# Quantised matmul attention and sparsemax-routed LoRA layer with tanh-gated residuals

A Trainium2 kernel in raw Bass, and a series of changes to it. Each change is traced through the code, then its result is given.

The kernel handles eight 128-row tiles of `x` in two batches. Each tile is normalised, quantised to uint8 and multiplied by the rounded context of its batch, and column and row sums supply the zero-point corrections. The result is normalised again and multiplied by weights split into high and low parts, with a routed low-rank term added into the same PSUM banks. Context chunks and weights stream through the six slots of `ring`; ScalarE, VectorE and GpSimd round, convert and split them while the tensor engine multiplies. All ordering between engines is by explicit semaphores, most of whose counts stand for items, tiles or halves.

## The inputs

The reference program's inputs, by name, type and shape:

~~~text
x: float32 [2, 512, 1024]
ctx_4096: float32 [2, 1024, 1024]
g_xattn: float32 [1]
g_ffn: float32 [1]
L0_xattn_x1_scale: float32 [1]
L0_xattn_x1_zp: float32 [1]
L0_xattn_x2_scale: float32 [1]
L0_xattn_x2_zp: float32 [1]
L0_ffn_W_base: float32 [1024, 1024]
L0_ffn_b_base: float32 [1024]
L0_ffn_W_router: float32 [8, 1024]
L0_ffn_b_router: float32 [8]
L0_ffn_lora_A: float32 [8, 1024, 16]
L0_ffn_lora_B: float32 [8, 16, 1024]
~~~

## The kernel

This version passes the check below.

~~~python
import concourse.bass as bass
from concourse import mybir
from contextlib import ExitStack
FP32 = mybir.dt.float32
FP32R = mybir.dt.float32r
FP16 = mybir.dt.float16
UINT8 = mybir.dt.uint8
INT32 = mybir.dt.int32
ALU = mybir.AluOpType
ACT = mybir.ActivationFunctionType
AX = mybir.AxisListType
P = 128
HALF = 512
EPS = 1e-5
MID = 128.0
N_SCALARS = 6
RING = 6
def flamingo_layer(nc, x, ctx, scalars, weights, b_base, lora_b, out):
    B, S, D = x.shape
    KC = D // P
    TILES = B * S // P
    TPB = S // P
    NH = D // HALF
    WC = weights.shape[1]
    ARW = WC - D
    ER = lora_b.shape[0]
    E = ARW - ER
    R = ER // E
    WIDE = 400
    CUTS = [0, WC - 2 * WIDE, WC - WIDE, WC]
    G = len(CUTS) - 1
    FIRST, SECOND, THIRD = range(G)
    HWT_AT = HALF - P
    assert CUTS[1] <= HWT_AT and ARW < CUTS[1]
    def group_cols(g):
        at = max(CUTS[g], ARW)
        return slice(at - ARW, CUTS[g + 1] - ARW), slice(at - CUTS[g], CUTS[g + 1] - CUTS[g])
    x_rows = x.rearrange("b (t p) d -> p (b t) d", p=P)
    out_rows = out.rearrange("b (t p) d -> p (b t) d", p=P)
    ctx_rows = ctx.rearrange("b (k p) n -> p b k n", p=P)
    w_rows = weights.rearrange("(k p) c -> p k c", p=P)
    KP = KC // 2
    items = [("ctx", b, k) for b in range(B) for k in range(KC)]
    items += [("w", g, kp) for g in (FIRST, SECOND) for kp in range(KP)]
    items += [("lb", 0, 0)] + [("w", THIRD, kp) for kp in range(KP)]
    FIRST_W = B * KC
    N_W = len(items) - FIRST_W
    BY_VECTOR = KP + 2
    with ExitStack() as stack:
        def sb(name, shape, dt):
            return stack.enter_context(nc.sbuf_tensor(name, shape, dt))
        def pb(name, shape, dt):
            return stack.enter_context(nc.psum_tensor(name, shape, dt))
        def sem(name):
            return stack.enter_context(nc.semaphore(name))
        xs = sb("xs", [P, TILES, D], FP32)
        ring = sb("ring", [P, RING, D], FP32)
        ctx_u8 = sb("ctx_u8", [P, 2, D], UINT8)
        ctxq = sb("ctxq", [P, B, KC, D], FP16)
        q_u8 = sb("q_u8", [P, 2, D], UINT8)
        q_16 = sb("q_16", [P, 2, D], FP16)
        qT = sb("qT", [P, 2, KC, P], FP16)
        col_term = sb("col_term", [P, B, D], FP32)
        w_hi = sb("w_hi", [P, KC, WC], FP32R)
        w_lo = sb("w_lo", [P, KC, WC], FP32R)
        lb_hi = sb("lb_hi", [P, D], FP32R)
        lb_lo = sb("lb_lo", [P, D], FP32R)
        xT_hi = sb("xT_hi", [P, 2, KC, P], FP32R)
        xT_lo = sb("xT_lo", [P, 2, KC, P], FP32R)
        hwT_hi = sb("hwT_hi", [P, P], FP32R)
        hwT_lo = sb("hwT_lo", [P, P], FP32R)
        late = ctxq[:, 0, :, :].rearrange("p k n -> p (k n)").bitcast(FP32)
        xn = late[:, 0:2 * D].rearrange("p (i d) -> p i d", i=2)
        bias = late[:, 2 * D:3 * D]
        hw = late[:, 3 * D:3 * D + ER]
        ident16 = sb("ident16", [P, P], FP16)
        ident32 = sb("ident32", [P, P], FP32)
        ones16 = sb("ones16", [P, P], FP16)
        sc = sb("sc", [P, N_SCALARS + E], FP32)
        cc = sb("cc", [P, 12], FP32)
        th = sb("th", [P, 2], FP32)
        inv_k = sb("inv_k", [P, E], FP32)
        ones_e = sb("ones_e", [P, E], FP32)
        rowsum = sb("rowsum", [P, TILES], FP32)
        row_term = sb("row_term", [P, TILES], FP32)
        stats = sb("stats", [P, 2, NH, 6], FP32)
        mv = sb("mv", [P, 2, 2], FP32)
        var_e = sb("var_e", [P, 1], FP32)
        rs = sb("rs", [P, 1], FP32)
        sd = sb("sd", [P, 1], FP32)
        qa = sb("qa", [P, 2], FP32)
        qm = sb("qm", [P, 2], FP32)
        stats2 = sb("stats2", [P, 2, NH, 6], FP32)
        mv2 = sb("mv2", [P, 2, 2], FP32)
        var2 = sb("var2", [P, 2], FP32)
        rs2 = sb("rs2", [P, 2], FP32)
        minus_half = sb("minus_half", [P, 2], FP32)
        lg = sb("lg", [P, E], FP32)
        lg_sorted = sb("lg_sorted", [P, E], FP32)
        cum = sb("cum", [P, E], FP32)
        cand = sb("cand", [P, E], FP32)
        tau = sb("tau", [P, 1], FP32)
        ew = sb("ew", [P, E], FP32)
        S1, Z1, S2, Z2 = (sc[:, i:i + 1] for i in range(4))
        b_router = sc[:, N_SCALARS:N_SCALARS + E]
        INV1, INV2, NZS1, C, D1, D2, CD1, CD2, NKZ1, SS = (cc[:, i:i + 1] for i in range(10))
        TX, TF = th[:, 0:1], th[:, 1:2]
        acc = [[pb(f"acc{s}{n}", [P, HALF], FP32) for n in range(G)] for s in range(2)]
        xbank = [pb(f"xbank{n}", [P, HALF], FP32) for n in range(NH)]
        qbank = acc[0][2][:, :].bitcast(FP16).rearrange("p (k c) -> p k c", c=P)
        def first_bank(t):
            bank = acc[t % 2][FIRST]
            return bank[:, 0:ER], bank[:, ER:ARW], bank[:, HWT_AT:HWT_AT + P]
        small_in = sem("small_in")
        x_in = [sem(f"x_in{t}") for t in range(TILES)]
        ring_in = [sem(f"ring_in{s}") for s in range(RING)]
        tanh_ready = sem("tanh_ready")
        consts_ready = sem("consts_ready")
        ident_zero = sem("ident_zero")
        ident_ready = sem("ident_ready")
        bias_ready = sem("bias_ready")
        vec = sem("vec")
        ctx_rounded = [sem("ctx_rounded0"), sem("ctx_rounded1")]
        ctx_ready = sem("ctx_ready")
        q_rounded = sem("q_rounded")
        q16_ready = sem("q16_ready")
        q_turned = sem("q_turned")
        qT_ready = sem("qT_ready")
        attn_half = sem("attn_half")
        added = sem("added")
        colsum_done = sem("colsum_done")
        col_ready = sem("col_ready")
        w_hi_done = sem("w_hi_done")
        w_lo_done = [sem("w_lo_done_v"), sem("w_lo_done_g")]
        moments = sem("moments")
        q_scale = sem("q_scale")
        rows_ready = sem("rows_ready")
        moments2 = sem("moments2")
        rs2_ready = sem("rs2_ready")
        gp = sem("gp")
        xn_ready = sem("xn_ready")
        biased = sem("biased")
        x_turned = sem("x_turned")
        xT_hi_done = sem("xT_hi_done")
        xT_lo_done = sem("xT_lo_done")
        first_done = sem("first_done")
        hw_ready = sem("hw_ready")
        hw_turned = sem("hw_turned")
        hwT_hi_done = sem("hwT_hi_done")
        hwT_lo_done = sem("hwT_lo_done")
        layer_part = sem("layer_part")
        stored = sem("stored")
        block = stack.enter_context(nc.Block())
        def ring_ready(eng, i):
            eng.wait_ge(ring_in[i % RING], 16 * (i // RING + 1))
        def low_ready(eng, i):
            n = i - FIRST_W + 1
            eng.wait_ge(w_lo_done[0], min(n, BY_VECTOR))
            if n > BY_VECTOR:
                eng.wait_ge(w_lo_done[1], n - BY_VECTOR)
        def ring_part(i):
            kind, g, _ = items[i]
            slot = ring[:, i % RING, :]
            if kind == "w":
                width = CUTS[g + 1] - CUTS[g]
                return slot[:, 0:2 * width].rearrange("p (k c) -> p k c", c=width)
            return slot
        def split_out(i):
            kind, g, kp = items[i]
            if kind == "lb":
                return lb_hi[:, :], lb_lo[:, :]
            at = (slice(None), slice(2 * kp, 2 * kp + 2), slice(CUTS[g], CUTS[g + 1]))
            return w_hi[at], w_lo[at]
        LB_ITEM = FIRST_W + 2 * KP
        def w_item(g, kp):
            return FIRST_W + g * KP + kp + (g == THIRD)
        X_AFTER = {2: 2, 4: 3, KC: 4, KC + 1: 5, KC + 5: 6, KC + 7: 7}
        @block.sync
        def _(sp):
            sp.dma_start(sc[:, :], scalars).then_inc(small_in, 16)
            for t in range(2):
                sp.dma_start(xs[:, t, :], x_rows[:, t, :]).then_inc(x_in[t], 16)
            for i, (kind, a, b) in enumerate(items):
                j = i - RING
                if j >= FIRST_W:
                    low_ready(sp, j)
                elif j >= 0:
                    sp.wait_ge(ctx_rounded[j // KC], j % KC + 1)
                if kind == "ctx":
                    src = ctx_rows[:, a, b, :]
                elif kind == "lb":
                    src = lora_b
                else:
                    src = w_rows[:, 2 * b:2 * b + 2, CUTS[a]:CUTS[a + 1]]
                sp.dma_start(ring_part(i), src).then_inc(ring_in[i % RING], 16)
                if i in X_AFTER:
                    t = X_AFTER[i]
                    sp.dma_start(xs[:, t, :], x_rows[:, t, :]).then_inc(x_in[t], 16)
                if i == FIRST_W + KP:
                    sp.wait_ge(attn_half, NH * TPB)
                    sp.dma_start(bias[:, :], b_base.partition_broadcast(P)).then_inc(small_in, 16)
            (c1, _), (c2, _), (c3, _) = (group_cols(g) for g in range(G))
            early, late_cols = slice(c1.start, c2.stop), c3
            for t in range(TILES):
                for cols, n in ((early, 2), (late_cols, 3)):
                    sp.wait_ge(added, NH * TILES + G * t + n)
                    sp.dma_start(out_rows[:, t, cols], xs[:, t, cols]).then_inc(stored, 16)
            sp.wait_ge(stored, 16 * TILES * 2)
        @block.gpsimd
        def _(pool):
            pool.memset(ident16[:, :], 0.0).then_inc(ident_zero, 1)
            pool.memset(ident32[:, :], 0.0).then_inc(ident_zero, 1)
            pool.memset(ones16[:, :], 1.0).then_inc(ident_ready, 1)
            pool.wait_ge(ident_zero, 2)
            for m in (ident16, ident32):
                pool.affine_select(out=m[:, :], in_=m[:, :], compare_op=ALU.not_equal, fill=1.0, base=0,
                                   pattern=[[-1, P]], channel_multiplier=1).then_inc(ident_ready, 1)
            pool.memset(minus_half[:, :], -0.5).then_inc(gp, 1)
            step = [1]
            def then_wait(ins):
                step[0] += 1
                ins.then_inc(gp, 1)
                pool.wait_ge(gp, step[0])
            def q_scales(t):
                i = slice(t % 2, t % 2 + 1)
                pool.wait_ge(moments, t + 1)
                then_wait(pool.tensor_scalar(var_e[:, :], mv[:, t % 2, 1:2], 1.0, EPS, ALU.mult, ALU.add))
                then_wait(pool.tensor_tensor(rs[:, :], var_e[:, :], minus_half[:, 0:1], ALU.pow))
                if t >= 2:
                    pool.wait_ge(q_rounded, t - 1)
                pool.tensor_scalar(qa[:, i], rs[:, :], INV1, 1.0, ALU.mult, ALU.mult)
                then_wait(pool.tensor_tensor(sd[:, :], var_e[:, :], rs[:, :], ALU.mult))
                pool.tensor_scalar(qm[:, i], sd[:, :], NZS1, mv[:, t % 2, 0:1], ALU.mult, ALU.add).then_inc(q_scale, 1)
            def ctx_to_16(b, k):
                pool.wait_ge(ctx_rounded[b], k + 1)
                pool.tensor_scalar(ctxq[:, b, k, :], ctx_u8[:, k % 2, :], 1.0, -MID, ALU.mult, ALU.add)\
                    .then_inc(ctx_ready, 1)
            def rsqrt2(t):
                i = slice(t % 2, t % 2 + 1)
                pool.wait_ge(moments2, t + 1)
                then_wait(pool.tensor_scalar(var2[:, i], mv2[:, t % 2, 1:2], 1.0, EPS, ALU.mult, ALU.add))
                pool.tensor_tensor(rs2[:, i], var2[:, i], minus_half[:, 0:1], ALU.pow).then_inc(rs2_ready, 1)
            def add_bias(t):
                pool.wait_ge(xn_ready, t + 1)
                pool.tensor_tensor(xs[:, t, :], xs[:, t, :], bias[:, :], ALU.add).then_inc(biased, 1)
            def low_part(i):
                pool.wait_ge(w_hi_done, i - FIRST_W + 1)
                hi, lo = split_out(i)
                pool.tensor_tensor(lo, ring_part(i), hi.bitcast(FP32), ALU.subtract).then_inc(w_lo_done[1], 1)
            pool.wait_ge(consts_ready, 1)
            q_scales(0)
            q_scales(1)
            for k in range(3):
                ctx_to_16(0, k)
            q_scales(2)
            for k in range(3, 5):
                ctx_to_16(0, k)
            q_scales(3)
            for k in range(5, KC):
                ctx_to_16(0, k)
            ctx_to_16(1, 0)
            q_scales(4)
            ctx_to_16(1, 1)
            q_scales(5)
            ctx_to_16(1, 2)
            rsqrt2(0)
            rsqrt2(1)
            for k in range(3, 6):
                ctx_to_16(1, k)
            q_scales(6)
            ctx_to_16(1, 6)
            q_scales(7)
            ctx_to_16(1, 7)
            for i in range(FIRST_W + BY_VECTOR, len(items)):
                low_part(i)
            pool.wait_ge(bias_ready, 1)
            for t in range(2):
                add_bias(t)
            for t in range(2, TILES):
                rsqrt2(t)
                add_bias(t)
        @block.scalar
        def _(act):
            act.wait_ge(small_in, 16)
            act.activation(th[:, :], sc[:, 4:6], ACT.Tanh).then_inc(tanh_ready, 1)
            def q_to_16(t):
                act.wait_ge(q_rounded, t + 1)
                if t >= 2:
                    act.wait_ge(q_turned, t - 1)
                act.activation(q_16[:, t % 2, :], q_u8[:, t % 2, :], ACT.Copy,
                               accum_out=rowsum[:, t:t + 1]).then_inc(q16_ready, 1)
            def q_out(t):
                act.wait_ge(q_turned, t + 1)
                if t >= 2:
                    act.wait_ge(attn_half, NH * (t - 1))
                act.activation(qT[:, t % 2, :, :], qbank[:, :, :], ACT.Copy, bias=-MID).then_inc(qT_ready, 1)
            def col_out(b):
                act.wait_ge(colsum_done, b + 1)
                for n in range(NH):
                    act.activation(col_term[:, b, n * HALF:(n + 1) * HALF], xbank[n][:, :], ACT.Copy, scale=CD1)\
                       .then_inc(col_ready, 1)
            def round_ctx(b, k):
                i = b * KC + k
                ring_ready(act, i)
                act.wait_ge(ctx_ready, i - 1)
                act.activation(ctx_u8[:, k % 2, :], ring_part(i), ACT.Identity, bias=Z2, scale=INV2)\
                   .then_inc(ctx_rounded[b], 1)
            def high_part(i):
                hi, _ = split_out(i)
                ring_ready(act, i)
                act.activation(hi, ring_part(i), ACT.Copy).then_inc(w_hi_done, 1)
            act.wait_ge(consts_ready, 1)
            for t in range(2):
                q_to_16(t)
                q_out(t)
            q_to_16(2)
            q_to_16(3)
            col_out(0)
            q_out(2)
            q_out(3)
            for k in range(3):
                round_ctx(1, k)
            q_to_16(4)
            q_out(4)
            round_ctx(1, 3)
            q_to_16(5)
            q_out(5)
            for k in range(4, KC):
                round_ctx(1, k)
            q_to_16(6)
            q_to_16(7)
            col_out(1)
            q_out(6)
            for i in range(FIRST_W, FIRST_W + 2):
                high_part(i)
            q_out(7)
            high_part(FIRST_W + 2)
            def xT_high(t):
                for n in range(NH):
                    act.wait_ge(x_turned, NH * t + n + 1)
                    act.activation(xT_hi[:, t % 2, n * 4:(n + 1) * 4, :],
                                   xbank[n][:, :].rearrange("p (k c) -> p k c", c=P), ACT.Copy)\
                       .then_inc(xT_hi_done, 1)
            def hwT_high(t):
                act.wait_ge(hw_turned, t + 1)
                act.activation(hwT_hi[:, :], first_bank(t)[2], ACT.Copy).then_inc(hwT_hi_done, 1)
            xT_high(0)
            for i in range(FIRST_W + 3, len(items)):
                high_part(i)
            for t in range(TILES):
                hwT_high(t)
                if t + 1 < TILES:
                    xT_high(t + 1)
        @block.vector
        def _(dve):
            step = [0]
            def then_wait(ins):
                step[0] += 1
                ins.then_inc(vec, 1)
                dve.wait_ge(vec, step[0])
            for e in range(E):
                dve.memset(inv_k[:, e:e + 1], 1.0 / (e + 1))
            dve.memset(ones_e[:, :], 1.0)
            dve.wait_ge(small_in, 16)
            dve.wait_ge(tanh_ready, 1)
            dve.reciprocal(INV1, S1)
            dve.reciprocal(INV2, S2)
            dve.scalar_tensor_tensor(NZS1, Z1, -1.0, S1, ALU.mult, ALU.mult)
            dve.tensor_scalar(D1, Z1, -1.0, MID, ALU.mult, ALU.add)
            dve.tensor_scalar(D2, Z2, -1.0, MID, ALU.mult, ALU.add)
            dve.tensor_scalar(NKZ1, Z1, -float(D), None, ALU.mult)
            then_wait(dve.tensor_tensor(SS, S1, S2, ALU.mult))
            then_wait(dve.tensor_tensor(C, SS, TX, ALU.mult))
            dve.tensor_tensor(CD1, C, D1, ALU.mult)
            then_wait(dve.tensor_tensor(CD2, C, D2, ALU.mult))
            dve.tensor_copy(tau[:, :], CD2).then_inc(consts_ready, 1)
            def tile_moments(t):
                dve.wait_ge(x_in[t], 16)
                if t >= 2:
                    dve.wait_ge(q_scale, t - 1)
                for n in range(NH):
                    ins = dve.bn_stats(stats[:, t % 2, n, :], xs[:, t, n * HALF:(n + 1) * HALF])
                then_wait(ins)
                dve.bn_aggr(mv[:, t % 2, :], stats[:, t % 2, :, :].rearrange("p n s -> p (n s)")).then_inc(moments, 1)
            def quantise(t):
                dve.wait_ge(q_scale, t + 1)
                if t >= 2:
                    dve.wait_ge(q16_ready, t - 1)
                dve.tensor_scalar(q_u8[:, t % 2, :], xs[:, t, :], qm[:, t % 2:t % 2 + 1], qa[:, t % 2:t % 2 + 1],
                                  ALU.subtract, ALU.mult).then_inc(q_rounded, 1)
            def round_ctx(k):
                ring_ready(dve, k)
                if k >= 2:
                    dve.wait_ge(ctx_ready, k - 1)
                dve.tensor_scalar(ctx_u8[:, k % 2, :], ring_part(k), INV2, Z2, ALU.mult, ALU.add)\
                   .then_inc(ctx_rounded[0], 1)
            def add_attention(t):
                for n in range(NH):
                    cols = slice(n * HALF, (n + 1) * HALF)
                    dve.wait_ge(attn_half, NH * t + n + 1)
                    dve.scalar_tensor_tensor(xs[:, t, cols], acc[t % 2][n][:, :], C, xs[:, t, cols],
                                             ALU.mult, ALU.add).then_inc(added, 1)
            def row_terms(b):
                ts = slice(b * TPB, (b + 1) * TPB)
                dve.wait_ge(q16_ready, (b + 1) * TPB)
                dve.tensor_scalar(row_term[:, ts], rowsum[:, ts], NKZ1, CD2, ALU.add, ALU.mult).then_inc(rows_ready, 1)
            def norm_moments(t):
                b = t // TPB
                dve.wait_ge(col_ready, NH * (b + 1))
                dve.wait_ge(rows_ready, b + 1)
                dve.wait_ge(added, NH * (t + 1))
                then_wait(dve.scalar_tensor_tensor(xs[:, t, :], xs[:, t, :], row_term[:, t:t + 1],
                                                   col_term[:, b, :], ALU.add, ALU.add))
                for n in range(NH):
                    ins = dve.bn_stats(stats2[:, t % 2, n, :], xs[:, t, n * HALF:(n + 1) * HALF])
                then_wait(ins)
                dve.bn_aggr(mv2[:, t % 2, :], stats2[:, t % 2, :, :].rearrange("p n s -> p (n s)")).then_inc(moments2, 1)
            def normalise(t):
                dve.wait_ge(rs2_ready, t + 1)
                if t >= 2:
                    dve.wait_ge(x_turned, NH * (t - 1))
                else:
                    dve.wait_ge(attn_half, NH * TPB)
                dve.tensor_scalar(xn[:, t % 2, :], xs[:, t, :], mv2[:, t % 2, 0:1], rs2[:, t % 2:t % 2 + 1],
                                  ALU.subtract, ALU.mult).then_inc(xn_ready, 1)
            def low_part(i):
                dve.wait_ge(w_hi_done, i - FIRST_W + 1)
                hi, lo = split_out(i)
                dve.tensor_tensor(lo, ring_part(i), hi.bitcast(FP32), ALU.subtract).then_inc(w_lo_done[0], 1)
            def xT_low(t):
                for n in range(NH):
                    dve.wait_ge(xT_hi_done, NH * t + n + 1)
                    dve.tensor_tensor(xT_lo[:, t % 2, n * 4:(n + 1) * 4, :],
                                      xbank[n][:, :].rearrange("p (k c) -> p k c", c=P),
                                      xT_hi[:, t % 2, n * 4:(n + 1) * 4, :].bitcast(FP32), ALU.subtract)\
                       .then_inc(xT_lo_done, 1)
            def route(t):
                h_psum, lg_psum, _ = first_bank(t)
                dve.wait_ge(first_done, t + 1)
                then_wait(dve.tensor_tensor(lg[:, :], lg_psum, b_router, ALU.add))
                then_wait(dve.max(lg_sorted[:, :], lg[:, :]))
                then_wait(dve.tensor_tensor_scan(cum[:, :], ones_e[:, :], lg_sorted[:, :], -1.0,
                                                 ALU.mult, ALU.add))
                then_wait(dve.tensor_tensor(cand[:, :], cum[:, :], inv_k[:, :], ALU.mult))
                then_wait(dve.reduce_max(tau[:, :], cand[:, :], AX.X))
                then_wait(dve.tensor_scalar(ew[:, :], lg[:, :], tau[:, 0:1], 0.0, ALU.subtract, ALU.max))
                dve.tensor_tensor(hw[:, :].rearrange("p (e r) -> p e r", r=R),
                                  h_psum.rearrange("p (e r) -> p e r", r=R),
                                  ew[:, :].unsqueeze(2).to_broadcast([P, E, R]), ALU.mult).then_inc(hw_ready, 1)
            def hwT_low(t):
                dve.wait_ge(hwT_hi_done, t + 1)
                dve.tensor_tensor(hwT_lo[:, :], first_bank(t)[2], hwT_hi[:, :].bitcast(FP32), ALU.subtract)\
                   .then_inc(hwT_lo_done, 1)
            def add_layer(t, g, nth):
                cols, at = group_cols(g)
                dve.wait_ge(layer_part, G * t + nth)
                dve.scalar_tensor_tensor(xs[:, t, cols], acc[t % 2][g][:, at], TF, xs[:, t, cols],
                                         ALU.mult, ALU.add).then_inc(added, 1)
            tile_moments(0)
            tile_moments(1)
            quantise(0)
            round_ctx(0)
            quantise(1)
            round_ctx(1)
            round_ctx(2)
            tile_moments(2)
            round_ctx(3)
            quantise(2)
            round_ctx(4)
            tile_moments(3)
            round_ctx(5)
            quantise(3)
            round_ctx(6)
            round_ctx(7)
            add_attention(0)
            add_attention(1)
            tile_moments(4)
            row_terms(0)
            add_attention(2)
            quantise(4)
            tile_moments(5)
            norm_moments(0)
            quantise(5)
            add_attention(3)
            norm_moments(1)
            normalise(0)
            normalise(1)
            tile_moments(6)
            tile_moments(7)
            quantise(6)
            quantise(7)
            row_terms(1)
            add_attention(4)
            add_attention(5)
            for i in range(FIRST_W, FIRST_W + 2):
                low_part(i)
            xT_low(0)
            for i in range(FIRST_W + 2, FIRST_W + 4):
                low_part(i)
            add_attention(6)
            for i in range(FIRST_W + 4, FIRST_W + BY_VECTOR):
                low_part(i)
            add_attention(7)
            dve.wait_ge(small_in, 32)
            dve.tensor_scalar(bias[:, :], bias[:, :], TF, None, ALU.mult).then_inc(bias_ready, 1)
            for t in range(TILES):
                route(t)
                hwT_low(t)
                if t + 2 < TILES:
                    norm_moments(t + 2)
                dve.wait_ge(biased, t + 1)
                add_layer(t, SECOND, 1)
                add_layer(t, FIRST, 2)
                if t + 1 < TILES:
                    xT_low(t + 1)
                if t + 2 < TILES:
                    normalise(t + 2)
                add_layer(t, THIRD, 3)
        @block.tensor
        def _(pe):
            pe.wait_ge(ident_ready, 3)
            def turn_q(t):
                pe.wait_ge(q16_ready, t + 1)
                if t:
                    pe.wait_ge(qT_ready, t)
                for k in range(KC):
                    ins = pe.transpose(qbank[:, k, :], q_16[:, t % 2, k * P:(k + 1) * P], ident16[:, :])
                ins.then_inc(q_turned, 1)
            def attend(t, n, k):
                return pe.matmul(acc[t % 2][n][:, :], qT[:, t % 2, k, :],
                                 ctxq[:, t // TPB, k, n * HALF:(n + 1) * HALF], start=(k == 0), stop=(k == KC - 1))
            def attend_first(b):
                t0 = b * TPB
                pe.wait_ge(qT_ready, t0 + 1)
                if b:
                    pe.wait_ge(added, NH * t0)
                    pe.wait_ge(col_ready, NH * b)
                for k in range(KC):
                    pe.wait_ge(ctx_ready, b * KC + k + 1)
                    for n in range(NH):
                        col = pe.matmul(xbank[n][:, :], ones16[:, :], ctxq[:, b, k, n * HALF:(n + 1) * HALF],
                                        start=(k == 0), stop=(k == KC - 1))
                    if k == KC - 1:
                        col.then_inc(colsum_done, 1)
                    for t in (t0, t0 + 1):
                        if k == 0 and t > t0:
                            pe.wait_ge(qT_ready, t + 1)
                        for n in range(NH):
                            ins = attend(t, n, k)
                            if k == KC - 1:
                                ins.then_inc(attn_half, 1)
            def attend_tile(t):
                pe.wait_ge(qT_ready, t + 1)
                pe.wait_ge(added, NH * (t - 1))
                for n in range(NH):
                    for k in range(KC):
                        ins = attend(t, n, k)
                    ins.then_inc(attn_half, 1)
            def turn_x(t):
                pe.wait_ge(xn_ready, t + 1)
                if t:
                    pe.wait_ge(xT_lo_done, NH * t)
                else:
                    pe.wait_ge(col_ready, NH * B)
                for k in range(KC):
                    ins = pe.transpose(xbank[k // 4][:, k % 4 * P:(k % 4 + 1) * P],
                                       xn[:, t % 2, k * P:(k + 1) * P], ident32[:, :])
                    if k % 4 == 3:
                        ins.then_inc(x_turned, 1)
            def layer(t, g, ks):
                cols = slice(CUTS[g], CUTS[g + 1])
                for k in ks:
                    if t == 0 and k % 2 == 0:
                        low_ready(pe, w_item(g, k // 2))
                    xh, xl = xT_hi[:, t % 2, k, :], xT_lo[:, t % 2, k, :]
                    for a, (l, r) in enumerate(((xl, w_hi), (xh, w_lo), (xh, w_hi))):
                        ins = pe.matmul(acc[t % 2][g][:, 0:CUTS[g + 1] - CUTS[g]], l, r[:, k, cols],
                                        start=(k == 0 and a == 0), stop=(k == KC - 1 and a == 2))
                return ins
            def experts(t, g):
                cols, at = group_cols(g)
                for l, r in ((hwT_lo, lb_hi), (hwT_hi, lb_lo), (hwT_hi, lb_hi)):
                    ins = pe.matmul(acc[t % 2][g][:, at], l[:, :], r[:, cols], start=False, stop=True,
                                    skip_group_check=True)
                ins.then_inc(layer_part, 1)
            turn_q(0)
            turn_q(1)
            attend_first(0)
            turn_q(2)
            turn_q(3)
            attend_tile(2)
            attend_tile(3)
            turn_q(4)
            turn_q(5)
            attend_first(1)
            turn_q(6)
            turn_q(7)
            turn_x(0)
            attend_tile(6)
            attend_tile(7)
            for t in range(TILES):
                if t == 0:
                    pe.wait_ge(added, NH * (TILES - 1))
                    pe.wait_ge(qT_ready, TILES)
                else:
                    pe.wait_ge(added, NH * TILES + G * (t - 1))
                pe.wait_ge(xT_lo_done, NH * (t + 1))
                layer(t, FIRST, range(KC)).then_inc(first_done, 1)
                layer(t, SECOND, range(KC - 2))
                pe.wait_ge(hw_ready, t + 1)
                pe.matmul(first_bank(t)[2], hw, ident32[:, :], is_transpose=True, start=False, stop=True,
                          skip_group_check=True).then_inc(hw_turned, 1)
                layer(t, SECOND, range(KC - 2, KC))
                pe.wait_ge(hwT_lo_done, t + 1)
                if t == 0:
                    low_ready(pe, LB_ITEM)
                experts(t, SECOND)
                experts(t, FIRST)
                if t + 1 < TILES:
                    turn_x(t + 1)
                layer(t, THIRD, range(KC))
                experts(t, THIRD)
def kernel(x, ctx_4096, g_xattn, g_ffn, L0_xattn_x1_scale, L0_xattn_x1_zp, L0_xattn_x2_scale, L0_xattn_x2_zp,
           L0_ffn_W_base, L0_ffn_b_base, L0_ffn_W_router, L0_ffn_b_router, L0_ffn_lora_A, L0_ffn_lora_B):
    import numpy as np
    import concourse.bacc as bacc
    from concourse.bass_utils import run_bass_kernel_spmd
    x = np.asarray(x)
    w_base, router = np.asarray(L0_ffn_W_base), np.asarray(L0_ffn_W_router)
    lora_a, lora_b = np.asarray(L0_ffn_lora_A), np.asarray(L0_ffn_lora_B)
    d_in = w_base.shape[1]
    scalars = np.concatenate([np.asarray(a).reshape(-1) for a in (
        L0_xattn_x1_scale, L0_xattn_x1_zp, L0_xattn_x2_scale, L0_xattn_x2_zp, g_xattn, g_ffn, L0_ffn_b_router)])
    arrays = {
        "x": x,
        "ctx": np.asarray(ctx_4096),
        "scalars": np.tile(scalars, (128, 1)),
        "weights": np.ascontiguousarray(np.concatenate(
            [lora_a.transpose(1, 0, 2).reshape(d_in, -1), router.T, w_base.T], axis=1)),
        "b_base": np.asarray(L0_ffn_b_base),
        "lora_b": np.ascontiguousarray(lora_b.reshape(-1, lora_b.shape[-1])),
    }
    nc = bacc.Bacc("TRN2", target_bir_lowering=False, num_devices=1)
    args = [nc.dram_tensor(f"in_{name}", a.shape, mybir.dt.from_np(a.dtype), kind="ExternalInput").ap()
            for name, a in arrays.items()]
    out = nc.dram_tensor("out_y", x.shape, mybir.dt.from_np(x.dtype), kind="ExternalOutput").ap()
    flamingo_layer(nc, *args, out)
    r = run_bass_kernel_spmd(nc, [{f"in_{name}": a for name, a in arrays.items()}], core_ids=[0])
    return r.results[0]["out_y"]
~~~

## The check

Each version is built for the chip and then run in the instruction-level simulator with its race detector on. The run must end, and the outputs must be finite and agree with the reference within bounds. A version can fail by a data race (a PSUM bank conflict among them), a semaphore race, a deadlock, NaN or inf, wrong values, a read of memory that it has not written, or a refusal by the build. The simulator fills memory that was never written with NaN and refuses most reads of bytes that still belong to an earlier tile.

## Change 1, to the kernel above

~~~diff
--- before.py
+++ after.py
@@ -45,7 +45,8 @@
     items += [("lb", 0, 0)] + [("w", THIRD, kp) for kp in range(KP)]
     FIRST_W = B * KC
     N_W = len(items) - FIRST_W
-    BY_VECTOR = KP + 2
+    LOW_BY = "VVVVGVGVGVGVG"
+    assert len(LOW_BY) == N_W
     with ExitStack() as stack:
         def sb(name, shape, dt):
             return stack.enter_context(nc.sbuf_tensor(name, shape, dt))
@@ -154,10 +155,10 @@
         def ring_ready(eng, i):
             eng.wait_ge(ring_in[i % RING], 16 * (i // RING + 1))
         def low_ready(eng, i):
-            n = i - FIRST_W + 1
-            eng.wait_ge(w_lo_done[0], min(n, BY_VECTOR))
-            if n > BY_VECTOR:
-                eng.wait_ge(w_lo_done[1], n - BY_VECTOR)
+            done = LOW_BY[:i - FIRST_W + 1]
+            eng.wait_ge(w_lo_done[0], done.count("V"))
+            if "G" in done:
+                eng.wait_ge(w_lo_done[1], done.count("G"))
         def ring_part(i):
             kind, g, _ = items[i]
             slot = ring[:, i % RING, :]
@@ -174,7 +175,7 @@
         LB_ITEM = FIRST_W + 2 * KP
         def w_item(g, kp):
             return FIRST_W + g * KP + kp + (g == THIRD)
-        X_AFTER = {2: 2, 4: 3, KC: 4, KC + 1: 5, KC + 5: 6, KC + 7: 7}
+        X_AFTER = {2: 2, 4: 3, KC - 1: 4, KC + 1: 5, KC + 5: 6, KC + 7: 7}
         @block.sync
         def _(sp):
             sp.dma_start(sc[:, :], scalars).then_inc(small_in, 16)
@@ -260,19 +261,20 @@
                 ctx_to_16(0, k)
             ctx_to_16(1, 0)
             q_scales(4)
-            ctx_to_16(1, 1)
+            for k in range(1, 4):
+                ctx_to_16(1, k)
             q_scales(5)
-            ctx_to_16(1, 2)
+            ctx_to_16(1, 4)
             rsqrt2(0)
+            ctx_to_16(1, 5)
             rsqrt2(1)
-            for k in range(3, 6):
-                ctx_to_16(1, k)
             q_scales(6)
             ctx_to_16(1, 6)
             q_scales(7)
             ctx_to_16(1, 7)
-            for i in range(FIRST_W + BY_VECTOR, len(items)):
-                low_part(i)
+            for i in range(FIRST_W, len(items)):
+                if LOW_BY[i - FIRST_W] == "G":
+                    low_part(i)
             pool.wait_ge(bias_ready, 1)
             for t in range(2):
                 add_bias(t)
@@ -315,17 +317,19 @@
                 q_out(t)
             q_to_16(2)
             q_to_16(3)
+            round_ctx(1, 0)
+            round_ctx(1, 1)
             col_out(0)
             q_out(2)
             q_out(3)
-            for k in range(3):
-                round_ctx(1, k)
+            round_ctx(1, 2)
             q_to_16(4)
+            round_ctx(1, 3)
             q_out(4)
-            round_ctx(1, 3)
+            round_ctx(1, 4)
             q_to_16(5)
             q_out(5)
-            for k in range(4, KC):
+            for k in range(5, KC):
                 round_ctx(1, k)
             q_to_16(6)
             q_to_16(7)
@@ -472,15 +476,15 @@
             quantise(3)
             round_ctx(6)
             round_ctx(7)
+            tile_moments(4)
             add_attention(0)
+            quantise(4)
             add_attention(1)
-            tile_moments(4)
+            tile_moments(5)
             row_terms(0)
+            quantise(5)
             add_attention(2)
-            quantise(4)
-            tile_moments(5)
             norm_moments(0)
-            quantise(5)
             add_attention(3)
             norm_moments(1)
             normalise(0)
@@ -498,14 +502,19 @@
             for i in range(FIRST_W + 2, FIRST_W + 4):
                 low_part(i)
             add_attention(6)
-            for i in range(FIRST_W + 4, FIRST_W + BY_VECTOR):
-                low_part(i)
             add_attention(7)
             dve.wait_ge(small_in, 32)
             dve.tensor_scalar(bias[:, :], bias[:, :], TF, None, ALU.mult).then_inc(bias_ready, 1)
+            for i in range(FIRST_W + 4, FIRST_W + 8):
+                if LOW_BY[i - FIRST_W] == "V":
+                    low_part(i)
             for t in range(TILES):
                 route(t)
                 hwT_low(t)
+                if t == 0:
+                    for i in range(FIRST_W + 8, len(items)):
+                        if LOW_BY[i - FIRST_W] == "V":
+                            low_part(i)
                 if t + 2 < TILES:
                     norm_moments(t + 2)
                 dve.wait_ge(biased, t + 1)
@@ -529,22 +538,24 @@
             def attend(t, n, k):
                 return pe.matmul(acc[t % 2][n][:, :], qT[:, t % 2, k, :],
                                  ctxq[:, t // TPB, k, n * HALF:(n + 1) * HALF], start=(k == 0), stop=(k == KC - 1))
-            def attend_first(b):
+            def sum_columns(b, k):
+                pe.wait_ge(ctx_ready, b * KC + k + 1)
+                if k == 0 and b:
+                    pe.wait_ge(col_ready, NH * b)
+                for n in range(NH):
+                    ins = pe.matmul(xbank[n][:, :], ones16[:, :], ctxq[:, b, k, n * HALF:(n + 1) * HALF],
+                                    start=(k == 0), stop=(k == KC - 1))
+                if k == KC - 1:
+                    ins.then_inc(colsum_done, 1)
+            def attend_first(b, summed):
                 t0 = b * TPB
-                pe.wait_ge(qT_ready, t0 + 1)
+                pe.wait_ge(qT_ready, t0 + 2)
                 if b:
                     pe.wait_ge(added, NH * t0)
-                    pe.wait_ge(col_ready, NH * b)
                 for k in range(KC):
-                    pe.wait_ge(ctx_ready, b * KC + k + 1)
-                    for n in range(NH):
-                        col = pe.matmul(xbank[n][:, :], ones16[:, :], ctxq[:, b, k, n * HALF:(n + 1) * HALF],
-                                        start=(k == 0), stop=(k == KC - 1))
-                    if k == KC - 1:
-                        col.then_inc(colsum_done, 1)
+                    if k >= summed:
+                        sum_columns(b, k)
                     for t in (t0, t0 + 1):
-                        if k == 0 and t > t0:
-                            pe.wait_ge(qT_ready, t + 1)
                         for n in range(NH):
                             ins = attend(t, n, k)
                             if k == KC - 1:
@@ -584,15 +595,18 @@
                                     skip_group_check=True)
                 ins.then_inc(layer_part, 1)
             turn_q(0)
+            sum_columns(0, 0)
             turn_q(1)
-            attend_first(0)
+            sum_columns(0, 1)
+            attend_first(0, 2)
             turn_q(2)
             turn_q(3)
             attend_tile(2)
             attend_tile(3)
             turn_q(4)
             turn_q(5)
-            attend_first(1)
+            sum_columns(1, 0)
+            attend_first(1, 1)
             turn_q(6)
             turn_q(7)
             turn_x(0)
~~~

The change splits the low parts of the weights between Vector and GpSimd by the string `LOW_BY`, moves several calls in the engines' streams, and issues some column sums ahead of attention. Two things are to be checked: whether every `low_part` is reachable before whatever waits for its count in `w_lo_done`, and whether the new orders of `round_ctx`, `ctx_to_16`, `q_scales` and `quantise` contain no cycle of waits.

`KC` is 8 and `FIRST_W` 16, so `LOW_BY` gives GpSimd items 20, 22, 24, 26 and 28, and Vector the other eight. Vector issues six of them before `route(0)`. The furthest load, item 28, asks `low_ready(22)` for 5 and 2. Hence `high_part(28)`, and `hwT_high(0)` behind it, need neither item 25 nor 27, which Vector subtracts after `hwT_low(0)`. The tensor engine asks for 7 and 8 only in tile 0's `THIRD` group, behind its wait on `hwT_lo_done`. GpSimd's five wait only on `w_hi_done`. All counts are reachable.

`round_ctx(1, 0)` and `round_ctx(1, 1)` ask `ctx_ready` for 7 and 8, which batch 0 supplies. `ctx_to_16(1, 0)` then opens `q_scales(4)`, whose `tile_moments(4)` precedes `add_attention(0)`. `quantise(4)` and `q_to_16(4)` follow.

`round_ctx(1, 3)` asks for 10, so `ctx_to_16(1, 3)` passes and `q_scales(5)` serves `quantise(5)`. `round_ctx(1, 7)` asks for 14, behind `rsqrt2(0)`, which needs only tile 0's `norm_moments`. `rsqrt2(1)` precedes `q_scales(6)`, as `normalise(1)` precedes `tile_moments(6)`. No cycle forms.

Verdict: it passes the check.

Result: the version passed the check.

## Change 2, on top of change 1

~~~diff
--- before.py
+++ after.py
@@ -322,14 +322,14 @@
             col_out(0)
             q_out(2)
             q_out(3)
-            round_ctx(1, 2)
+            for k in range(3):
+                round_ctx(1, k)
             q_to_16(4)
+            q_out(4)
             round_ctx(1, 3)
-            q_out(4)
-            round_ctx(1, 4)
             q_to_16(5)
             q_out(5)
-            for k in range(5, KC):
+            for k in range(4, KC):
                 round_ctx(1, k)
             q_to_16(6)
             q_to_16(7)
~~~

The change regroups the scalar engine's `round_ctx` calls after `q_out(3)` into loops over `range(3)` and `range(4, KC)`, and puts `q_out(4)` ahead of `round_ctx(1, 3)`. Two things are to be checked: whether `q_out(4)` can finish without anything that waits for `round_ctx(1, 3)`, and whether each count of `ctx_rounded[1]` stands for one new chunk of `ctx_u8`, read from a `ring` slot still holding it.

`q_out(4)` waits for `q_turned` 5 and `attn_half` 6. `turn_q(4)` needs `q_to_16(4)`, issued just ahead, and stands behind `attend_tile(2)` and `attend_tile(3)`, which need `added` 2 and 4. `add_attention(1)` follows `quantise(4)`, and of batch 1's chunks `q_scales(4)` stands behind `ctx_to_16(1, 0)` only. Nothing in this chain needs `round_ctx(1, 3)`, so the first place holds.

The version it starts from issues `round_ctx(1, 0)` and `round_ctx(1, 1)` before `col_out(0)`, and those two lines stay. The new `range(3)` loop issues both again. The first `round_ctx(1, 0)` raises `ctx_rounded[1]` to 1, which is what SP awaits before loading item 14 into slot 2, the slot of item 8. That load takes `ring_in[2]` to 48. The second `round_ctx(1, 0)` reads slot 2 behind `ring_in[2]` 32, so the load can overwrite the slot under it.

The repeat also rewrites `ctx_u8[:, 0, :]` behind `ctx_ready` 7, which does not cover `ctx_to_16(1, 0)`, and `ctx_rounded[1]` gets ten increments for eight chunks. The activation reads its `ring` input before it writes, so the `ring` race comes first.

Verdict: it fails with a data race.

Result: the version failed with a data race.

~~~text
RaceCondition: Single-core race (core 0)
READ(ring) without proper synchronization with prior op WRITE(ring) that updates ring_in2 to 48, but this READ only waited on ring_in2 >= 32. The prior op is SDMA packets on HWDGE queue of SP (qSPDynamicHW) engines 0,1,2,3,4,5,6,7,8,9,10,11,12,13,14,15 (#22 on engine 0).
Prior Instruction I-83 :  SP DMACopy wait:S[ctx_rounded1]>=1 out=[dt.float32@ring_set+2048:[[6144, 128], [1, 1024]]] in=[dt.float32@in_ctx_set+1835008:[[1024, 128], [1, 1024]]] queue=qSPDynamicHW mode=Copy oob_is_err=True cce_op=AluOpType.bypass single_packet=False ant_dge_precooked=True  update:S[ring_in2]+=16
[cut]
~~~

## Change 3, to the kernel above

~~~diff
--- before.py
+++ after.py
@@ -472,15 +472,15 @@
             quantise(3)
             round_ctx(6)
             round_ctx(7)
+            tile_moments(4)
             add_attention(0)
+            quantise(4)
             add_attention(1)
-            tile_moments(4)
+            tile_moments(5)
             row_terms(0)
+            quantise(5)
             add_attention(2)
-            quantise(4)
-            tile_moments(5)
             norm_moments(0)
-            quantise(5)
             add_attention(3)
             norm_moments(1)
             normalise(0)
@@ -498,8 +498,6 @@
             for i in range(FIRST_W + 2, FIRST_W + 4):
                 low_part(i)
             add_attention(6)
-            for i in range(FIRST_W + 4, FIRST_W + BY_VECTOR):
-                low_part(i)
             add_attention(7)
             dve.wait_ge(small_in, 32)
             dve.tensor_scalar(bias[:, :], bias[:, :], TF, None, ALU.mult).then_inc(bias_ready, 1)
~~~

The change moves Vector's `tile_moments` and `quantise` calls for tiles 4 and 5 earlier among the `add_attention` calls, and takes out the `low_part` loop between `add_attention(6)` and `add_attention(7)`. Two things are to be checked: whether `q_scales(4)` and `q_scales(5)` can complete before the `add_attention` calls now behind `quantise`, and whether `w_lo_done[0]` reaches every count that `low_ready` asks of it.

On GpSimd `ctx_to_16(1, 0)` precedes `q_scales(4)` and needs `round_ctx(1, 0)`, which ScalarE issues behind `q_out(3)`. `q_out(3)` waits for `q_turned` 4 and `attn_half` 4; `attend_first(0)`, `turn_q(2)` and `turn_q(3)` supply these without a wait on `added`. `tile_moments(4)` stands ahead of `add_attention(0)`, and `tile_moments(5)` ahead of `add_attention(2)`. Both `q_scales` calls complete, so the first place holds.

`BY_VECTOR` is 6 and `FIRST_W` 16. Vector's loops now cover items 16, 17 and 18, 19, which is four increments of `w_lo_done[0]`. GpSimd starts at item 22. `low_ready(20)` asks for `min(5, 6)`, that is 5.

SP asks it before loading item 26, and the tensor engine asks it at `k` 0 of `layer(0, SECOND, ...)`. Both stop. `high_part(26)` waits for that load, with `hwT_high(0)` behind it, and GpSimd's `low_part(26)` waits for `w_hi_done` 11. Vector passes `route(0)`, since the first group needs only 4, then stops in `hwT_low(0)` on `hwT_hi_done`. The count stays at 4.

Verdict: it deadlocks.

Result: the version deadlocked.

~~~text
DeadlockException: Deadlock detected!
simulate(): machine quiescent with 45 timeline(s) still parked — deadlock:
  core 0 I-110: parked on SemWait { wait: SyncWait { sync_type: semaphore, id: 133, ant_name: Some("w_lo_done_v"), wait_mode: sem_ge_imm, wait_value: Some(5), wait_reg: None }, receive_overhead_ns: 0 }
  core 0 I-1278: parked on DeviceAcquire { device: Engine { engine: PE, component: WAIT_STAGE }, role: OTHER, parts: DeviceParts { mask: 65535, mode: 0 } }
  core 0 I-1278: parked on SemWait { wait: SyncWait { sync_type: semaphore, id: 133, ant_name: Some("w_lo_done_v"), wait_mode: sem_ge_imm, wait_value: Some(5), wait_reg: None }, receive_overhead_ns: 29 }
  core 0 I-1279: parked on DeviceAcquire { device: Engine { engine: PE, component: WAIT_STAGE }, role: OTHER, parts: DeviceParts { mask: 65535, mode: 0 } }
[cut]
~~~

## Change 4, on top of change 1

~~~diff
--- before.py
+++ after.py
@@ -505,9 +505,6 @@
             add_attention(7)
             dve.wait_ge(small_in, 32)
             dve.tensor_scalar(bias[:, :], bias[:, :], TF, None, ALU.mult).then_inc(bias_ready, 1)
-            for i in range(FIRST_W + 4, FIRST_W + 8):
-                if LOW_BY[i - FIRST_W] == "V":
-                    low_part(i)
             for t in range(TILES):
                 route(t)
                 hwT_low(t)
~~~

The change takes out Vector's loop over items `FIRST_W + 4` to `FIRST_W + 7`, which stood between the scaling of `bias` and the tile loop. Two things are to be checked: whether each item marked "V" in `LOW_BY` has its part of `w_lo` written and counted in `w_lo_done[0]`, and whether the waits in `route(0)` and `hwT_low(0)` can be met by work that precedes them.

`LOW_BY` marks eight items for Vector: 16 to 19, 21, 23, 25 and 27. Its loops before `route(0)` now cover 16 to 19, and the loop inside tile 0 covers 25 and 27 after `hwT_low(0)`. So `w_lo_done[0]` stands at 4 when `route(0)` begins, while `low_ready(21)` asks for 5.

`route(0)` needs `first_done` 1, and `layer(0, FIRST, ...)` asks for at most 4, so it passes and raises `hw_ready`. `hwT_low(0)` needs `hwT_hi_done` 1. The tensor engine stops at `k` 2 of `layer(0, SECOND, ...)` on 5, before its transpose of `hw`. SP stops on the same 5 before loading item 27, so ScalarE stops in `high_part(27)`, ahead of `hwT_high(0)`. Vector therefore waits on both, and both wait on a fifth increment that sits in `low_part(25)`, behind `hwT_low(0)`.

Items 25 and 27 would also be counted in place of 21 and 23, whose `w_lo` stays unwritten. Those calls lie behind the stopped wait, so the deadlock comes first.

Verdict: it deadlocks.

Result: the version deadlocked.

~~~text
DeadlockException: Deadlock detected!
simulate(): machine quiescent with 21 timeline(s) still parked — deadlock:
  core 0 I-113: parked on SemWait { wait: SyncWait { sync_type: semaphore, id: 133, ant_name: Some("w_lo_done_v"), wait_mode: sem_ge_imm, wait_value: Some(5), wait_reg: None }, receive_overhead_ns: 0 }
  core 0 I-1286: parked on SemWait { wait: SyncWait { sync_type: semaphore, id: 133, ant_name: Some("w_lo_done_v"), wait_mode: sem_ge_imm, wait_value: Some(5), wait_reg: None }, receive_overhead_ns: 12 }
  core 0 I-292: parked on SemWait { wait: SyncWait { sync_type: semaphore, id: 132, ant_name: Some("w_hi_done"), wait_mode: sem_ge_imm, wait_value: Some(13), wait_reg: None }, receive_overhead_ns: 35 }
[cut]
~~~

## Change 5, on top of change 1

~~~diff
--- before.py
+++ after.py
@@ -538,24 +538,22 @@
             def attend(t, n, k):
                 return pe.matmul(acc[t % 2][n][:, :], qT[:, t % 2, k, :],
                                  ctxq[:, t // TPB, k, n * HALF:(n + 1) * HALF], start=(k == 0), stop=(k == KC - 1))
-            def sum_columns(b, k):
-                pe.wait_ge(ctx_ready, b * KC + k + 1)
-                if k == 0 and b:
-                    pe.wait_ge(col_ready, NH * b)
-                for n in range(NH):
-                    ins = pe.matmul(xbank[n][:, :], ones16[:, :], ctxq[:, b, k, n * HALF:(n + 1) * HALF],
-                                    start=(k == 0), stop=(k == KC - 1))
-                if k == KC - 1:
-                    ins.then_inc(colsum_done, 1)
-            def attend_first(b, summed):
+            def attend_first(b):
                 t0 = b * TPB
-                pe.wait_ge(qT_ready, t0 + 2)
+                pe.wait_ge(qT_ready, t0 + 1)
                 if b:
                     pe.wait_ge(added, NH * t0)
+                    pe.wait_ge(col_ready, NH * b)
                 for k in range(KC):
-                    if k >= summed:
-                        sum_columns(b, k)
+                    pe.wait_ge(ctx_ready, b * KC + k + 1)
+                    for n in range(NH):
+                        col = pe.matmul(xbank[n][:, :], ones16[:, :], ctxq[:, b, k, n * HALF:(n + 1) * HALF],
+                                        start=(k == 0), stop=(k == KC - 1))
+                    if k == KC - 1:
+                        col.then_inc(colsum_done, 1)
                     for t in (t0, t0 + 1):
+                        if k == 0 and t > t0:
+                            pe.wait_ge(qT_ready, t + 1)
                         for n in range(NH):
                             ins = attend(t, n, k)
                             if k == KC - 1:
@@ -595,18 +593,15 @@
                                     skip_group_check=True)
                 ins.then_inc(layer_part, 1)
             turn_q(0)
-            sum_columns(0, 0)
             turn_q(1)
-            sum_columns(0, 1)
-            attend_first(0, 2)
+            attend_first(0)
             turn_q(2)
             turn_q(3)
             attend_tile(2)
             attend_tile(3)
             turn_q(4)
             turn_q(5)
-            sum_columns(1, 0)
-            attend_first(1, 1)
+            attend_first(1)
             turn_q(6)
             turn_q(7)
             turn_x(0)
~~~

The change folds `sum_columns` back into `attend_first` on the tensor engine, so that no column sum precedes it, and leaves the other engines' streams as they are. Two things are to be checked: whether the `xbank` sums of the second batch start only after `col_out(0)` has read the first, and whether the waits on `qT_ready`, `ctx_ready` and `added` can be met under the other engines' present order.

`attend_first(1)` waits `col_ready` for `NH * b`, which is 2, before its first matmul into `xbank`. `col_out(0)` makes two increments, one for each `xbank[n]` it has read. It starts on `colsum_done` 1, attached to the `n` 1 matmul at `k` 7. The Trainium skill's page "PSUM — Partial Sum Buffer" states that matmuls complete in program order, so the `n` 0 bank is finished too. The first sums are read before the second begin.

`attend_first(0)` follows `turn_q(0)` and `turn_q(1)`; `q_out(0)` and `q_out(1)` give `qT_ready` 1 and 2, and batch 0's chunks need no attention result.

For batch 1, `qT_ready` 5 and 6 come from `q_out(4)` and `q_out(5)`, served by `turn_q(4)` and `turn_q(5)` just ahead. `added` 8 comes from `add_attention(3)`, fed by `attend_tile(3)`. `ctx_ready` 9 to 16 needs `rsqrt2(1)`, `q_scales(6)` and `q_scales(7)`. Vector reaches their inputs with `attn_half` 8 and `col_ready` 2, both complete without batch 1's attention. Every wait is met.

Verdict: it passes the check.

Result: the version passed the check.
